# A change to a kernel

A Trainium2 kernel in Tile. Each change is traced through the code before it is run; then its result is given, and at the end why.

## The inputs

From the reference program:

~~~python
kernel_name = 'mk_gnn_resnorm_d2_gnn_r8_4ca959'
~~~

The reference program's inputs, by name, type and shape:

~~~text
x: float32 [1250, 512]
src: int32 [40000]
dst: int32 [40000]
edge_attr_64: float32 [40000, 64]
L0_gnn_ln1_g: float32 [512]
L0_gnn_ln1_b: float32 [512]
L0_gnn_Wl: float32 [512, 512]
L0_gnn_Wr: float32 [512, 512]
L0_gnn_att: float32 [8, 64]
L0_gnn_gat_bias: float32 [512]
L0_gnn_ln2_g: float32 [512]
L0_gnn_ln2_b: float32 [512]
L0_gnn_W1: float32 [512, 2048]
L0_gnn_b1: float32 [2048]
L0_gnn_W2: float32 [2048, 512]
L0_gnn_b2: float32 [512]
L1_gnn_W_e: float32 [64, 512]
L1_gnn_b_e: float32 [512]
L1_gnn_W1: float32 [512, 1024]
L1_gnn_b1: float32 [1024]
L1_gnn_g1: float32 [1024]
L1_gnn_beta1: float32 [1024]
L1_gnn_W2: float32 [1024, 512]
L1_gnn_b2: float32 [512]
L1_gnn_g2: float32 [512]
L1_gnn_beta2: float32 [512]
L1_gnn_eps: float32 []
~~~

## The kernel

This version passes the check below. Parts that the changes do not touch are left out, as marked.

~~~python
from contextlib import ExitStack
import concourse.bass as bass
import concourse.tile as tile
from concourse import mybir
from concourse._compat import with_exitstack
F32 = mybir.dt.float32
BF16 = mybir.dt.bfloat16
I32 = mybir.dt.int32
AF = mybir.ActivationFunctionType
OP = mybir.AluOpType
AX = mybir.AxisListType
PSUM = bass.MemoryType.PSUM
DRAM = bass.MemoryType.DRAM
P = 128
N = 1250
D = 512
HEADS = 8
CH = D // HEADS
# ... lines 19 to 21 left out
KD = D // P
NB = 10
PN = [128] * 9 + [98]
EP, ET = 125, 320
# ... lines 26 to 31 left out
TW = D + 2 * HEADS
BIG = 1e30
LN_EPS = 1e-5
NCH = [(0, 512), (512, 512), (1024, 226)]
@with_exitstack
def general_path(ctx, tc, x, src, dst, edge_attr, ln1_g, ln1_b, Wl, Wr, att, gat_bias,
# ... lines 38 to 65 left out
    const = ctx.enter_context(tc.tile_pool(name="const", bufs=1))
# ... lines 67 to 69 left out
    def row(ap, n, name, pool=const):
# ... lines 71 to 75 left out
    ident = const.tile([P, P], F32, name="ident")
    nc.vector.tensor_scalar(ident, jp, 0.0, None, op0=OP.is_equal)
# ... lines 78 to 87 left out
    ln_eps = const.tile([P, 1], F32, name="ln_eps")
# ... lines 89 to 93 left out
    first = const.tile([P, 3], F32, name="first")
# ... lines 95 to 102 left out
    cols = const.tile([P, 52], F32, name="cols")
    with tc.tile_pool(name="colsp", bufs=1) as cp, tc.tile_pool(name="colsq", bufs=1, space=PSUM) as cq:
        rows = cp.tile([52, P], F32, name="rows")
        at = 0
# ... lines 107 to 109 left out
        pt = cq.tile([P, 52], F32, name="pt")
# ... lines 111 to 119 left out
        nc.scalar.activation(rs, var, AF.Sqrt, bias=ln_eps)
        nc.vector.reciprocal(rs, rs)
    with tc.tile_pool(name="fillp", bufs=1) as fp:
# ... lines 123 to 134 left out
    with ExitStack() as s1:
        wp = s1.enter_context(tc.tile_pool(name="wp", bufs=1))
        np_ = s1.enter_context(tc.tile_pool(name="np", bufs=2))
        nq = s1.enter_context(tc.tile_pool(name="nq", bufs=1, space=PSUM))
# ... lines 139 to 143 left out
        sp = s1.enter_context(tc.tile_pool(name="sp", bufs=1))
        sw = s1.enter_context(tc.tile_pool(name="sw", bufs=1))
        sq = s1.enter_context(tc.tile_pool(name="sq", bufs=2, space=PSUM))
# ... lines 147 to 181 left out
        for t0 in range(0, ET, TG):
# ... lines 183 to 188 left out
            for t1 in range(t0, t0 + TG, 4):
                pr = sq.tile([EP, 4, P], F32, name="pr")
# ... lines 191 to 194 left out
                    same = sw.tile([EP, EP], BF16, name="same")
# ... lines 196 to 219 left out
        rs = np_.tile([P, NB], F32, name="rs", bufs=1)
        inverse_std(rs, mv[:, :, 1])
        for b in range(NB):
# ... lines 223 to 228 left out
            pt = nq.tile([P, KD, P], F32, name="pt1")
            for k in range(KD):
                nc.tensor.transpose(pt[:, k, :pn], h[:pn, k * P:(k + 1) * P], ident[:pn, :pn])
            hT = np_.tile([P, KD, P], F32, name="hT")
            nc.scalar.copy(hT[:, :, :pn], pt[:, :, :pn])
            for w, table in ((wl, xl_t), (wr, xr_t)):
                pm = nq.tile([P, D], F32, name="pm")
# ... lines 236 to 245 left out
    G = 8
    rec_read = None
    att_puts = []
    with ExitStack() as s2:
        ip = s2.enter_context(tc.tile_pool(name="ip", bufs=2))
        ep = s2.enter_context(tc.tile_pool(name="ep", bufs=2))
        eq = s2.enter_context(tc.tile_pool(name="eq", bufs=2, space=PSUM))
# ... lines 253 to 274 left out
        def same_dst(pool, psum, t0, n):
# ... lines 276 to 278 left out
            S = pool.tile([P, 4, P], F32, name="S")
# ... lines 280 to 282 left out
        for g0 in range(0, NT, G):
# ... lines 284 to 287 left out
            for q0 in range(0, g, 4):
# ... lines 289 to 294 left out
                xv = xr[:, :n, :]
# ... lines 296 to 318 left out
            pm = eq.tile([P, G * HEADS], F32, name="pm2", tag="ptr")
# ... lines 320 to 324 left out
            for q0 in range(0, g, 4):
                n = min(4, g - q0)
                t0 = g0 + q0
                S = same_dst(ep, eq, t0, n)
                xv = xl[:, q0:q0 + n, :].rearrange("p t (h c) -> p (t h) c", c=CH)
# ... lines 330 to 333 left out
                for j in range(n):
                    ps = eq.tile([P, D], F32, name="pnum", bufs=3)
# ... lines 336 to 359 left out
    with ExitStack() as s3:
        mp = s3.enter_context(tc.tile_pool(name="mp", bufs=1))
        mw = s3.enter_context(tc.tile_pool(name="mw", bufs=3))
        mq = s3.enter_context(tc.tile_pool(name="mq", bufs=2, space=PSUM))
        part = mp.tile([P, 3, TW + 1], F32, name="part")
# ... lines 365 to 454 left out
    with ExitStack() as s3:
        mp = s3.enter_context(tc.tile_pool(name="mp2", bufs=1))
        mw = s3.enter_context(tc.tile_pool(name="mw2", bufs=3))
        hp = s3.enter_context(tc.tile_pool(name="hp", bufs=2))
        hq = s3.enter_context(tc.tile_pool(name="hq", bufs=2, space=PSUM))
        rs = mp.tile([P, NB], F32, name="rs3")
# ... lines 461 to 463 left out
        for n0, nn in NCH:
            hT = hp.tile([P, KD, 512], F32, name="hT3", bufs=1)
# ... lines 466 to 484 left out
            for b in blocks:
                pn = PN[b]
                o = b * P - n0
                py = hq.tile([P, D], F32, name="py")
# ... lines 489 to 491 left out
                xv = x_sb[:pn, b, :]
# ... lines 493 to 498 left out
        for b in range(NB):
            pn = PN[b]
            xv = x_sb[:pn, b, :]
# ... lines 502 to 506 left out
    vp = ctx.enter_context(tc.tile_pool(name="vp", bufs=1))
# ... lines 508 to 512 left out
    with ExitStack() as s4:
        fp = s4.enter_context(tc.tile_pool(name="fp", bufs=3))
        fq = s4.enter_context(tc.tile_pool(name="fq", bufs=2, space=PSUM))
# ... lines 516 to 518 left out
        for t0 in range(0, NT, 4):
# ... lines 520 to 532 left out
            S = same_dst(fp, fq, t0, n)
# ... lines 534 to 540 left out
            for j in range(n):
                ps = fq.tile([P, D], F32, name="ps5")
# ... lines 543 to 551 left out
    with ExitStack() as s5:
        lp = s5.enter_context(tc.tile_pool(name="lp", bufs=1))
        lw = s5.enter_context(tc.tile_pool(name="lw", bufs=3))
        lq = s5.enter_context(tc.tile_pool(name="lq", bufs=2, space=PSUM))
        own = owners(lp)
        part = lp.tile([P, 3, D], F32, name="part5")
        for c, m in TC:
            nc.sync.dma_start(part[:m, c, :], aggc_t[c * P:c * P + m, :])
        hT = lp.tile([P, KD, N], F32, name="hT5")
# ... lines 561 to 603 left out
        for b in range(NB):
# ... lines 605 to 608 left out
            xv = x_sb[:pn, b, :]
            nc.vector.tensor_add(xv, xv, pt[:pn])
            row_stats(lw, mv, b, xv)
        rs = lp.tile([P, NB], F32, name="rs6")
# ... lines 613 to 619 left out
KB = [44, 40, 37, 35, 33, 32, 31, 29, 27, 25]
KO = [sum(KB[:b]) for b in range(NB)]
# ... lines 622 to 625 left out
CX = CH + 1
LEFT, RIGHT = 20, 44
MID = RIGHT - LEFT
XW = HEADS * CX
CN, GB = 5, 7
GN = 20
ORDER = range(NB - 1, -1, -1)
NEG = 1e38
# ... lines 634 to 638 left out
def gnn_kernel(ctx, tc, x, src, dst, edge_attr, ln1_g, ln1_b, Wl, Wr, att, gat_bias,
# ... lines 640 to 647 left out
    def scatter(table, idx, rows, bound, group):
        s = nc.gpsimd.indirect_dma_start(
            out=table, out_offset=bass.IndirectOffsetOnAxis(ap=idx, axis=0),
            in_=rows, in_offset=None, bounds_check=bound, oob_is_err=False)
        tc.declare_no_dep(s.ins, group=group, reason="rows are unique")
        tc.add_to_no_dep_group(group, s.ins)
        return s
    def gather(rows, table, idx):
        return nc.gpsimd.indirect_dma_start(
            out=rows, out_offset=None, in_=table,
# ... lines 658 to 662 left out
    const = ctx.enter_context(tc.tile_pool(name="const", bufs=1))
    def row(ap, n, name, pool=const):
        t = pool.tile([P, n], F32, name=name)
        nc.sync.dma_start(t, bass.AP(tensor=ap.tensor, offset=ap.offset, ap=[[0, P], [1, n]]))
        return t
    jp = const.tile([P, P], I32, name="jp")
    nc.gpsimd.iota(jp, pattern=[[1, P]], base=0, channel_multiplier=-1)
# ... lines 670 to 677 stand in the diff
            def __getattr__(self, name):
                def call(*args, **kw):
                    ins = getattr(engine, name)(*args, **kw)
                    if latest:
                        tc.add_manual_dep(ins.ins, latest["ins"].ins.name, no_sync, reason="order of the program")
# ... lines 683 to 692 left out
    cols = const.tile([P, 72], F32, name="cols")
# ... lines 694 to 696 left out
    order = const.tile([P, KD, P], F32, name="order")
    wr = const.tile([P, KD, D], F32, name="wr")
    nxr9 = const.tile([P, HEADS, CX], F32, name="nxr9")
    ncols = const.tile([P, 2 * KD], F32, name="ncols")
    src_v = src.rearrange("(e o) -> e o", o=1)
    def to_src(engine, s_f, s_n, b):
        ks = slice(KO[b], KO[b] + KB[b])
# ... lines 704 to 706 left out
    with ExitStack() as s0:
        kl = s0.enter_context(tc.tile_pool(name="kl", bufs=1))
        hT = kl.tile([P, KD, N], F32, name="hT")
        wl = kl.tile([P, KD, D], F32, name="wl")
        hn = kl.tile([P, NB, D], F32, name="hn")
        q_b = kl.tile([P, D], F32, name="q_b")
        so = kl.tile([P, NB, 4], F32, name="so")
        bad = kl.tile([P, 3], F32, name="bad")
        s_n = kl.tile([P, KB[NB - 1]], I32, name="s_n")
        s_f = kl.tile([P, KB[NB - 1]], F32, name="s_f")
        xn = kl.tile([P, D], F32, name="xn")
        xT = kl.tile([P, KD, P], F32, name="xT")
        rT = kl.tile([P, KD, P], F32, name="rT")
        ones = kl.tile([P, P], F32, name="ones")
        xs = [kl.tile([P, HEADS, CX], F32, name=f"xo{b}") for b in range(NB)]
        t = kl.tile([P, HEADS, CH], F32, name="t")
        kp = s0.enter_context(tc.tile_pool(name="kp", bufs=1))
        kq = s0.enter_context(tc.tile_pool(name="kq", bufs=1, space=PSUM))
        lq = s0.enter_context(tc.tile_pool(name="lq", bufs=2, space=PSUM))
        V, A, T = (inorder(e) for e in (nc.vector, nc.scalar, nc.tensor))
# ... lines 727 to 736 left out
        rows = kp.tile([72, P], F32, name="rows")
        at = 0
# ... lines 739 to 753 left out
        V.tensor_scalar(ident, jp, 0.0, None, op0=OP.is_equal)
        V.memset(ones, 1.0)
        V.memset(ln_eps, LN_EPS)
        same = kp.tile([P, 2, P], F32, name="same")
# ... lines 758 to 774 left out
        held = kp.tile([P, 1], F32, name="held")
        V.tensor_scalar(held, free, -1.0, 1.0, op0=OP.mult, op1=OP.add)
        past = kp.tile([P, 1], F32, name="past")
        V.tensor_scalar(past, free, float(KB[0]), None, op0=OP.mult)
# ... lines 779 to 781 left out
        V.tensor_scalar(f_d, ident[:EP, :EP], f_f, None, op0=OP.mult)
        pa = kq.tile([P, KD], F32, name="pa", tag="pka")
        T.transpose(pa, att_r, ident[:KD, :KD])
# ... lines 785 to 789 left out
        V.tensor_scalar(pos, ac, 0.0, None, op0=OP.is_gt)
# ... lines 791 to 799 left out
        line = kp.tile([P, NB], I32, name="line")
# ... lines 801 to 807 left out
        V.tensor_scalar(back_, back_, low_, None, op0=OP.add)
# ... lines 809 to 811 left out
        V.tensor_scalar(flip, rk, float(RIGHT), -2.0, op0=OP.is_ge, op1=OP.mult)
        V.tensor_scalar(sg, pos, 2.0, -1.0, op0=OP.mult, op1=OP.add)
        V.scalar_tensor_tensor(q, flip, 1.0, sg, op0=OP.add, op1=OP.mult)
        V.scalar_tensor_tensor(val, ac, 0.8, q, op0=OP.mult, op1=OP.mult)
        V.tensor_mul(ac, ac, sg)
# ... lines 817 to 823 stand in the diff
        ordering(0, val)
        rs = kp.tile([P, 2, NB], F32, name="rs")
        w_t = kp.tile([P, KD, D], F32, name="w_t")
        def stats(*blocks):
            for b in blocks:
# ... lines 829 to 831 left out
        def root(b0, b1_):
            A.activation(rs[:, 0, b0:b1_], mv[:, b0:b1_, 1], AF.Sqrt, bias=ln_eps)
        def spread(b0, b1_):
            V.reciprocal(rs[:, 0, b0:b1_], rs[:, 0, b0:b1_])
            V.scalar_tensor_tensor(rs[:, 1, b0:b1_], mv[:, b0:b1_, 0], -1.0, rs[:, 0, b0:b1_], op0=OP.mult, op1=OP.mult)
        def normed(engine, *blocks):
            for b in blocks:
                pn = PN[b]
                if engine is V:
                    V.tensor_scalar(hn[:pn, b, :], x_sb[:pn, b, :], mv[:pn, b, 0:1], rs[:pn, 0, b:b + 1],
                                    op0=OP.subtract, op1=OP.mult)
                else:
                    A.activation(hn[:pn, b, :], x_sb[:pn, b, :], AF.Identity,
                                 scale=rs[:pn, 0, b:b + 1], bias=rs[:pn, 1, b:b + 1])
                nc.sync.dma_start(hn_t[b * P:b * P + pn, :], hn[:pn, b, :])
        def turned(n0, nn):
            for k in range(KD):
                pt = lq.tile([P, 512], F32, name="pt1")
                for b in range(n0 // P, (n0 + nn + P - 1) // P):
                    pn = PN[b]
                    T.transpose(pt[:, b * P - n0:b * P - n0 + pn], hn[:pn, b, k * P:(k + 1) * P], ident[:pn, :pn])
                A.activation(hT[:, k, n0:n0 + nn], pt[:, :nn], AF.Identity,
                             scale=cols[:, 52 + k:53 + k], bias=cols[:, 56 + k:57 + k])
        pms = {}
        def product(b):
            pms[b] = pm = lq.tile([P, D], F32, name="pm")
            for k in range(KD):
                T.matmul(pm[:PN[b]], hT[:, k, b * P:b * P + PN[b]], wl[:, k, :], start=(k == 0), stop=(k == KD - 1))
        def taken(b):
            A.copy(xs[b][:PN[b], :, 1:], pms.pop(b)[:PN[b]].rearrange("p (h c) -> p h c", c=CH))
        def lin(*blocks):
            for b in blocks:
                o, pn = xs[b], PN[b]
                V.scalar_tensor_tensor(t[:pn], o[:pn, :, 1:], 0.25, q_b[:pn].rearrange("p (h c) -> p h c", c=CH),
                                       op0=OP.mult, op1=OP.mult)
                V.tensor_reduce(o[:pn, :, 0:1], t[:pn], axis=AX.X, op=OP.add)
                nc.sync.dma_start(xl_t[b * P:b * P + pn, :], o[:pn].rearrange("p h c -> p (h c)"))
# ... lines 869 to 873 left out
            pt = lq.tile([P, KD, P], F32, name="pt1")
# ... lines 875 to 878 left out
        for r in range(KD):
            pm = lq.tile([P, KD, P], F32, name="pm")
# ... lines 881 to 886 left out
        V.scalar_tensor_tensor(t4, all_, float(LEFT), t4, op0=OP.is_lt, op1=OP.add)
        V.scalar_tensor_tensor(t4, all_, float(RIGHT), t4, op0=OP.is_gt, op1=OP.add)
        V.scalar_tensor_tensor(t4, ac, 1e12, t4, op0=OP.is_gt, op1=OP.add)
# ... lines 890 to 894 left out
        pt = kq.tile([P, 72], F32, name="pt", tag="s")
# ... lines 896 to 938 left out
        V.tensor_tensor(d_f, d_i, d2_i, op=OP.is_gt)
# ... lines 940 to 998 left out
        first = kp.tile([P, NB], F32, name="first")
        V.tensor_scalar(first, kb, -1.0, float(E), op0=OP.mult, op1=OP.add)
        zero = kp.tile([1, HEADS, CX], F32, name="zero")
# ... lines 1002 to 1004 left out
        lin(4, 5)
        full = kp.tile([P, NB], F32, name="full")
        sl = so[:, NB - 1, :]
        V.scalar_tensor_tensor(sl[:, 0:1], sl[:, 0:1], held, past, op0=OP.mult, op1=OP.add)
        V.tensor_add(sl[:, 0:1], sl[:, 0:1], sv[:, 0:1])
        V.tensor_tensor(first, first, so[:, :, 0], op=OP.min)
        V.tensor_copy(w_i, first)
        gather(s_n, src_v, w_i[:, NB - 1:NB])
        V.tensor_copy(v_i, so[:, :, 2])
        V.scalar_tensor_tensor(sl[:, 2:3], sl[:, 2:3], held, sv[:, 2:3], op0=OP.mult, op1=OP.add)
        V.tensor_scalar(v_c, so[:, :, 2], float(N - 1), None, op0=OP.min)
        gather(xn, hn_t, v_c[:, NB - 1:NB])
# ... lines 1017 to 1021 left out
        product(7)
        taken(7)
        lin(6)
        skip = kp.tile([P, NB], F32, name="skip")
        V.tensor_sub(skip, so[:, :, 0], first)
        sh = kp.tile([P, NB, KB[0]], F32, name="sh")
        in_ = kp.tile([P, NB, KB[0]], F32, name="in_")
        shape = [P, NB, KB[0]]
        V.tensor_tensor(sh, kk[:, None, :].to_broadcast(shape), skip[:, :, None].to_broadcast(shape), op=OP.subtract)
        V.tensor_tensor(in_, sh, so[:, :, 1:2].to_broadcast(shape), op=OP.is_lt)
        V.scalar_tensor_tensor(ok, sh, 0.0, in_, op0=OP.is_ge, op1=OP.mult)
        lin(7)
        product(8)
        pb = kq.tile([1, 3], F32, name="pb", tag="s")
        T.matmul(pb, ones[:, 0:1], bad, start=True, stop=True)
        to_src(V, s_f, s_n, NB - 1)
        bad1 = kp.tile([1, 1], F32, name="bad1")
# ... lines 1039 to 1044 stand in the diff
        A.copy(sgn, q_b.rearrange("p (h c) -> p h c", c=CH)[:, :, LEFT:RIGHT])
        A.copy(undo, pu_)
        pg = kq.tile([P, KD], F32, name="pg", tag="s")
# ... lines 1048 to 1073 stand in the diff
            fdram = sa.enter_context(tc.tile_pool(name="fdram", bufs=1, space=DRAM))
            xb_t = fdram.tile([N + 1, D], F32, name="xb_t")
            xo_t = fdram.tile([NP, D], F32, name="xo_t")
            eps1 = row(eps, 1, "eps1", fast)
            nc.vector.tensor_scalar(eps1, eps1, 1.0, None, op0=OP.add)
            back = fast.tile([P, P], F32, name="back")
            nc.vector.tensor_scalar(back, jp, float(-V0), None, op0=OP.is_equal)
            lone = fast.tile([P, 1], F32, name="lone")
            nc.vector.tensor_scalar(lone, jp[:, 0:1], float(-VN), -0.1 * BIG, op0=OP.is_le, op1=OP.mult)
            s2 = sa.enter_context(ExitStack())
            early = {}
# ... lines 1085 to 1090 stand in the diff
        ap = s1.enter_context(tc.tile_pool(name="ap", bufs=1))
        sp = s1.enter_context(tc.tile_pool(name="sp", bufs=3))
        bp = s1.enter_context(tc.tile_pool(name="bp", bufs=1))
        aq = s1.enter_context(tc.tile_pool(name="aq", bufs=1, space=PSUM))
        V, A, T, G = (inorder(e) for e in (nc.vector, nc.scalar, nc.tensor, nc.gpsimd))
        def get(rows, table, idx):
            return G.indirect_dma_start(out=rows, out_offset=None, in_=table,
                                        in_offset=bass.IndirectOffsetOnAxis(ap=idx, axis=0))
        def heads(t):
            return t.rearrange("p (h c) -> p h c", c=CH)
        none = bp.tile([1, D], F32, name="none", tag="t")
        V.memset(none, -NEG)
        nc.sync.dma_start(xb_t[N:N + 1, :], none)
        low = ap.tile([P, HEADS], F32, name="low")
        V.memset(low, -0.1 * BIG)
        be_b = row(b_e, D, "be_b", ap)
        b2_1 = ap.tile([1, D], F32, name="b2_1")
# ... lines 1108 to 1113 stand in the diff
            for k in range(KD):
                after(nc.sync.dma_start(w1[:, k, :], W1[k * P:(k + 1) * P, :]), [ins], "behind the first gathers")
            for f in range(0, FF // P, 4):
                after(nc.sync.dma_start(w2[:, f:f + 4, :], W2[f * P:(f + 4) * P, :].rearrange("(f p) d -> p f d", p=P)),
                      [ins], "behind the first gathers")
        def normed_of(b):
            blk = dict(b=b, xn=bp.tile([P, D], F32, name="xn"))
            get(blk["xn"], hn_t, v_c[:, b:b + 1])
            return blk
        def slots_of(b):
# ... lines 1124 to 1126 left out
            for _ in range(3):
                yield
            to_src(V, s_f[:, 0:KB[b]], s_n[:, 0:KB[b]], b)
        def rows_of(blk):
            blk["xx"] = bp.tile([P, D], F32, name="xx", bufs=3)
            get(blk["xx"], x, v_c[:, blk["b"]:blk["b"] + 1])
        def place():
            yield "late"
            while held["ps"] == 2:
                yield
                yield "late"
            held["ps"] += 1
        def xr_of(blk):
            yield from place()
            pt = aq.tile([P, KD, P], F32, name="pt1", tag="pu", bufs=4)
            for k in range(KD):
                T.transpose(pt[:, k, :], blk["xn"][:, k * P:(k + 1) * P], ident)
            yield
            xT = bp.tile([P, KD, P], F32, name="xT", tag="t")
            for k in range(KD):
                A.activation(xT[:, k, :], pt[:, k, :], AF.Identity,
                             scale=ncols[:, k:k + 1], bias=ncols[:, KD + k:KD + k + 1])
            held["ps"] -= 1
            yield from place()
            pm = aq.tile([P, D], F32, name="pm", tag="pu", bufs=4)
# ... lines 1152 to 1158 stand in the diff
        def wr_order():
            w_t = w1[:, 0, :].rearrange("p (k d) -> p k d", k=KD)
            yield "late"
            pts = []
            for k in range(KD):
                pts.append(aq.tile([P, KD, P], F32, name="pt1", tag="pu", bufs=4))
                for r in range(KD):
                    T.transpose(pts[k][:, r, :], wr[:, r, k * P:(k + 1) * P], ident)
            yield
            for k in range(KD):
                A.copy(w_t[:, k, :], pts[k].rearrange("p r n -> p (r n)"))
            yield "late"
            pms = []
            for r in range(KD):
                pms.append(aq.tile([P, KD, P], F32, name="pm", tag="pu", bufs=4))
                for k in range(KD):
                    T.matmul(pms[r][:, k, :], w_t[:, k, r * P:(r + 1) * P], order[:, k, :], start=True, stop=True)
            yield
# ... lines 1177 to 1183 stand in the diff
            V.bn_stats(st, t)
            V.bn_aggr(mv, st)
            rs = sp.tile([P, 2], F32, name="rs")
            A.activation(rs[:, 0:1], mv[:, 1:2], AF.Sqrt, bias=ln_eps)
            yield
            V.reciprocal(rs[:, 0:1], rs[:, 0:1])
            V.scalar_tensor_tensor(rs[:, 1:2], mv[:, 0:1], -1.0, rs[:, 0:1], op0=OP.mult, op1=OP.mult)
            A.activation(o, t, AF.Identity, scale=rs[:, 0:1], bias=rs[:, 1:2])
        def head_of(blk):
            acc = blk["acc"]
            if "xx" not in blk:
                rows_of(blk)
            yield from place()
            pt = aq.tile([P, KD, P], F32, name="pt3", tag="pu", bufs=4)
            for k in range(KD):
                T.transpose(pt[:, k, :], acc[:, k * P:(k + 1) * P], ident)
            yield
            aT = bp.tile([P, KD, P], F32, name="aT")
            for k in range(KD):
                A.activation(aT[:, k, :], pt[:, k, :], AF.Identity, bias=gcols[:, k:k + 1])
            held["ps"] -= 1
            yield
            yield from place()
            px = aq.tile([P, KD, P], F32, name="px", tag="pu", bufs=4)
            for k in range(KD):
                T.matmul(px[:, k, :], aT[:, k, :], undo[:, k, :], start=True, stop=True)
            for _ in range(3):
                yield
            V.tensor_add(acc, px.rearrange("p k n -> p (k n)"), blk["xx"])
            held["ps"] -= 1
            held["head"] = 0
            while held["h"]:
                yield
            held["h"] = 1
            h = bp.tile([P, D], F32, name="h")
            yield from norm(blk["acc"], h)
            y = blk["xx"]
            V.tensor_add(y, y, blk["acc"])
            held["acc"] -= 1
            while held["hT"] == 2:
                yield
            held["hT"] += 1
            yield from place()
            pt = aq.tile([P, KD, P], F32, name="pt2", tag="pu", bufs=4)
            for k in range(KD):
                T.transpose(pt[:, k, :], h[:, k * P:(k + 1) * P], ident)
            held["h"] = 0
            yield
            hT = bp.tile([P, KD, P], F32, name="hT", bufs=2)
            for k in range(KD):
                A.activation(hT[:, k, :], pt[:, k, :], AF.Identity,
                             scale=cols[:, 60 + k:61 + k], bias=cols[:, 64 + k:65 + k])
# ... lines 1236 to 1242 stand in the diff
            for f in range(nf + 3):
                if f < nf:
                    pus.append(aq.tile([P, P], F32, name="pu", tag="pu", bufs=4))
                    for k in range(KD):
                        T.matmul(pus[f], w1[:, k, f * P:(f + 1) * P], hT[:, k, :], start=(k == 0), stop=(k == KD - 1))
                if 0 < f <= nf:
                    uTs.append(bp.tile([P, P], F32, name="uT", bufs=4))
                    A.activation(uTs[f - 1], pus[f - 1], AF.Gelu, bias=cols[:, f - 1:f])
                if f == nf:
                    held["hT"] -= 1
                    if not b:
                        A.activation(sp.tile([P, 1], F32, name="none_"), ln_eps, AF.Sqrt)
                if f >= 3:
                    T.matmul(py, uTs[f - 3], w2[:, f - 3, :], start=False, stop=(f == nf + 2))
                yield
            others.append(end_of(b, y, py))
# ... lines 1259 to 1264 stand in the diff
            nc.sync.dma_start(xo_t[b * P:(b + 1) * P, :], xo)
            xb = order.rearrange("p k n -> p (k n)")
            V.tensor_add(xb, xo, be_b)
            for _ in range(4 if b else 0):
                yield
# ... lines 1270 to 1272 left out
            tc.declare_no_dep(s.ins, group="xb", reason="rows are unique")
# ... lines 1274 to 1280 left out
        def step_others():
            if done and not held["head"]:
                held["head"] = 1
                others.append(head_of(done.pop(0)))
            for t in list(others):
                step(t)
        def step_lates():
            todo = list(lates)
            lates.clear()
# ... lines 1290 to 1296 stand in the diff
        def drain(what, most):
            while held[what] > most:
                step_others()
                part()
                step_lates()
        def scores(g, c):
            c0, cn = g["cuts"][c]
            xg = gp.tile([P, CN, XW], F32, name="xg")
            for j in range(cn):
                at = KO[g["b"]] + g["k0"] + c0 + j
                get(xg[:, j, :], xl_t, src_i[:, at:at + 1])
            z = ap.tile([P, CN, XW], F32, name="z")
            z4, x4 = (t.rearrange("p n (h c) -> p n h c", c=CX)[:, :cn] for t in (z, xg))
            nxr = g["blk"]["nxr"]
            for op, c_, d_ in ((OP.max, 0, RIGHT + 1), (OP.min, RIGHT + 1, CX)):
                V.tensor_tensor(z4[:, :, :, c_:d_], x4[:, :, :, c_:d_],
                                nxr[:, None, :, c_:d_].to_broadcast([P, cn, HEADS, d_ - c_]), op=op)
            zm = z4[:, :, :, LEFT + 1:RIGHT + 1]
            V.tensor_tensor(zm, zm, sgn[:, None, :, :].to_broadcast([P, cn, HEADS, MID]), op=OP.mult)
            V.tensor_reduce(g["S"][:, c0:c0 + cn, :].rearrange("p n h -> p (n h)"),
                            z[:, :cn, :].rearrange("p n (h c) -> p (n h) c", c=CX), axis=AX.X, op=OP.add)
            g["xg"].append(xg)
        def softmax(g):
            n, S, blk = g["n"], g["S"], g["blk"]
            m_old = blk["m"]
            m = sp.tile([P, HEADS], F32, name="m")
            V.tensor_reduce(m, S[:, :n, :].rearrange("p n h -> p h n"), axis=AX.X, op=OP.max)
            V.tensor_tensor(m, m, m_old, op=OP.max)
            V.tensor_copy(S[:, n, :], m_old)
            blk["m"] = m
            g["w"] = w = sp.tile([P, GN + 1, HEADS], F32, name="w")
            V.tensor_tensor(S[:, :n + 1, :], S[:, :n + 1, :], m[:, None, :].to_broadcast([P, n + 1, HEADS]),
                            op=OP.subtract)
            A.activation(w[:, :n + 1, :], S[:, :n + 1, :], AF.Exp)
# ... lines 1331 to 1357 stand in the diff
                drain("acc", 2)
                held["acc"] += 1
                blk["den"] = gd
                blk["acc"] = bp.tile([P, D], F32, name="acc", bufs=3)
                ins = A.copy(blk["acc"], pacc)
                if g["b"] == ORDER[0]:
                    load_ffn(ins)
                return
            acc = blk["acc"]
            den = sp.tile([P, HEADS], F32, name="den")
            V.tensor_mul(den, blk["den"], r)
            V.tensor_add(den, den, gd)
            blk["den"] = den
            if not g["last"]:
                V.tensor_mul(heads(acc), heads(acc), r[:, :, None].to_broadcast([P, HEADS, CH]))
                V.tensor_add(acc, acc, pacc)
                return
            rd = sp.tile([P, 2, HEADS], F32, name="rd")
            V.tensor_scalar(rd[:, 0, :], den, 1e-16, None, op0=OP.add)
            V.reciprocal(rd[:, 0, :], rd[:, 0, :])
            V.tensor_mul(rd[:, 1, :], rd[:, 0, :], r)
            if g["b"] == NB - 1:
                V.tensor_mul(heads(acc), heads(acc), r[:, :, None].to_broadcast([P, HEADS, CH]))
                V.tensor_add(acc, acc, pacc)
                pa = aq.tile([P, D], F32, name="pa", tag="pu", bufs=4)
                T.matmul(pa, back, acc, start=True, stop=True)
                pd = aq.tile([P, 2, HEADS], F32, name="pd", tag="pu", bufs=4)
                T.matmul(pd[:, 0, :], back, den, start=True, stop=True)
                T.matmul(pd[:, 1, :], back, blk["m"], start=True, stop=True)
                over["acc"] = ap.tile([P, D], F32, name="oacc")
                A.copy(over["acc"], pa)
                over["den"] = ap.tile([P, HEADS], F32, name="oden")
                A.copy(over["den"], pd[:, 0, :])
                over["m"] = ap.tile([P, HEADS], F32, name="om")
                A.activation(over["m"], pd[:, 1, :], AF.Identity, bias=lone)
                V.tensor_mul(heads(acc), heads(acc), rd[:, 0, :, None].to_broadcast([P, HEADS, CH]))
            else:
                V.tensor_mul(heads(acc), heads(acc), rd[:, 1, :, None].to_broadcast([P, HEADS, CH]))
                t = bp.tile([P, D], F32, name="t")
                V.tensor_mul(heads(t), heads(pacc), rd[:, 0, :, None].to_broadcast([P, HEADS, CH]))
                V.tensor_add(acc, acc, t)
            done.append(blk)
        over = {}
        groups = []
        for b in ORDER:
            cuts = [(0, 20), (20, 16), (36, 8)] if b == 0 else parts(KB[b], GN)
            for k0, n in cuts:
                groups.append(dict(b=b, k0=k0, n=n, first=(k0 == 0), last=(k0 + n == KB[b]), cuts=parts(n, CN), xg=[]))
        groups[0]["cuts"] = [(0, 2)] + [(2 + a, k) for a, k in parts(groups[0]["n"] - 2, CN)]
        blk = dict(b=ORDER[0], nxr=nxr9)
        before = merging = ahead = weighing = None
        for i, g in enumerate(groups):
            if g["first"]:
                if i:
                    blk, ahead = ahead, None
                blk["m"] = low
                if g["b"] == 0:
                    drain("acc", 2)
# ... lines 1416 to 1422 stand in the diff
                if c == nc_ - 1:
                    softmax(g)
                if c == 0:
                    if not i:
# ... lines 1427 to 1441 stand in the diff
                quota = 4 if ready else 3
                for _ in range(todo):
# ... lines 1444 to 1459 stand in the diff
            part()
            step_lates()
        return V, A, T
    def begin(s2, early):
        er = s2.enter_context(tc.tile_pool(name="er", bufs=1, side="right"))
        early["ep"] = ep = s2.enter_context(tc.tile_pool(name="ep", bufs=2, side="right"))
# ... lines 1466 to 1483 left out
    def second(s2, early, xb_t, xo_t, eps1, back, V, A, T):
        vp = s2.enter_context(tc.tile_pool(name="vp", bufs=1))
        v1, v2, we, ep = (early[k] for k in ("v1", "v2", "we", "ep"))
        x_out = vp.tile([P, NB, D], F32, name="x_out")
        hT = vp.tile([P, KD, N], F32, name="hT5")
        z1 = vp.tile([P, 2 * KD, N], F32, name="z1")
        ready = {3: [(0, 512), (1152, N - 1152)], 6: [(512, 384)], 7: [(896, P)], 8: [(1024, P)]}
        order_ = [c for b in sorted(ready) for c in ready[b]]
        st1 = vp.tile([P, 2 * KD, len(order_), 6], F32, name="st1")
        lw = s2.enter_context(tc.tile_pool(name="lw2", bufs=2))
        lq = s2.enter_context(tc.tile_pool(name="lq2", bufs=1, space=PSUM))
        def first_dense(c, pool=None, T=nc.tensor, A=nc.scalar, V=nc.vector):
            n0, nn = c
            i = order_.index(c)
            for f in range(2 * KD):
                pz = (pool or lq).tile([P, 512], F32, name="pz")
                for k in range(KD):
                    T.matmul(pz[:, :nn], v1[:, k, f * P:(f + 1) * P], hT[:, k, n0:n0 + nn],
# ... lines 1502 to 1505 left out
        with ExitStack() as s3:
            xp_ = s3.enter_context(tc.tile_pool(name="xsp", bufs=9))
            eq = s3.enter_context(tc.tile_pool(name="eq", bufs=2, space=PSUM))
            hq = s3.enter_context(tc.tile_pool(name="hq", bufs=1, space=PSUM))
            pend = {u: ea for u, ea in zip(spans, early["features"])}
            def turn(b, e0, en, c0, cn, act=nc.scalar):
                at = spans.index((b, e0, en))
# ... lines 1513 to 1528 left out
            def edges(b, at0, cn, eaT, pd):
                for j in range(0, cn, 2):
# ... lines 1531 to 1538 left out
                    xv = xs[:, :m, :]
# ... lines 1540 to 1559 left out
            for n, (b, e0, en, c0, cn) in enumerate(units):
# ... lines 1561 to 1567 left out
                ahead = turn(*units[n + 1], nc.scalar if n else A) if n + 1 < len(units) else None
# ... lines 1569 to 1583 left out
        lp = s2.enter_context(tc.tile_pool(name="lp", bufs=1))
# ... lines 1585 to 1615 left out
        def add_back(f, i):
# ... lines 1617 to 1623 left out
            xv = x_out[:, full[0]:full[0] + nb, f * P:(f + 1) * P]
            V.tensor_add(xv, xv, pt[:, :nb, :])
            for b in blocks:
                pn = PN[b]
                if pn < P:
                    xv = x_out[:pn, b, f * P:(f + 1) * P]
# ... lines 1630 to 1642 left out
        rs = lp.tile([P, NB], F32, name="rs6")
# ... lines 1644 to 1689 left out
~~~

## The check

Each version is built for the chip and then run in the instruction-level simulator with its race detector on. The run must end, and the outputs must be finite and agree with the reference within bounds. A version can fail by a data race, a semaphore race, a deadlock, NaN or inf, wrong values, a read of memory that it has not written, or a refusal by the build. The simulator fills memory that was never written with NaN and refuses most reads of bytes that still belong to an earlier tile. Tile gives a tile its slot at its first write; tiles of one tag take their slots in the order in which the code first writes them, while other ready work may be reordered; a deadlock over slots is found when the kernel is built.

## Change 1, to the kernel above

~~~diff
--- before.py
+++ after.py
@@ -670,8 +670,7 @@
     ident = const.tile([P, P], F32, name="ident")
     ln_eps = const.tile([P, 1], F32, name="ln_eps")
     def inverse_std(rs, var):
-        nc.scalar.activation(rs, var, AF.Sqrt, bias=ln_eps[:rs.shape[0]])
-        nc.vector.reciprocal(rs, rs)
+        nc.gpsimd.tensor_scalar(rs, var, LN_EPS, -0.5, op0=OP.add, op1=OP.pow)
     def inorder(engine):
         latest = {}
         class Kept:
@@ -817,7 +816,7 @@
         V.tensor_scalar(t4, ac, 1e-12, None, op0=OP.is_lt)
         V.tensor_add(val, val, t4)
         V.tensor_scalar(rk, rk, low_, None, op0=OP.subtract)
-        orders = [order, *(kl.tile([P, KD, P], F32, name=f"order{i}") for i in range(2))]
+        orders = [order, *(kp.tile([P, KD, P], F32, name=f"order{i}") for i in range(2))]
         def ordering(i, v):
             for k in range(KD):
                 V.tensor_scalar(orders[i][:, k, :], jp, rk[:, k:k + 1], v[:, k:k + 1], op0=OP.is_equal, op1=OP.mult)
@@ -1039,6 +1038,26 @@
         V.tensor_reduce(bad1, pb, axis=AX.X, op=OP.max)
         V.tensor_scalar(flag, bad1, 1.0, None, op0=OP.min)
         taken(8)
+        pt = lq.tile([P, KD, P], F32, name="pt1")
+        for k in range(KD):
+            T.transpose(pt[:, k, :], xn[:, k * P:(k + 1) * P], ident)
+        A.mul(ncols, cols[:, 52:60], -1.0)
+        for k in range(KD):
+            A.activation(xT[:, k, :], pt[:, k, :], AF.Identity,
+                         scale=ncols[:, k:k + 1], bias=ncols[:, KD + k:KD + k + 1])
+        product(9)
+        taken(9)
+        lin(8, 9)
+        V.memset(nxr9[:, :, 0:1], -NEG)
+        pr = lq.tile([P, KD, P], F32, name="pt1")
+        for r in range(KD):
+            for k in range(KD):
+                T.matmul(pr[:, r, :], wr[:, k, r * P:(r + 1) * P], xT[:, k, :], start=(k == 0), stop=(k == KD - 1))
+        A.copy(rT, pr)
+        pm = lq.tile([P, KD, P], F32, name="pm")
+        for r in range(KD):
+            T.matmul(pm[:, r, :], rT[:, r, :], order[:, r, :], start=True, stop=True)
+        A.copy(nxr9[:, :, 1:], pm.rearrange("p k n -> p (k n)").rearrange("p (h c) -> p h c", c=CH))
         pu_ = lq.tile([P, KD, P], F32, name="pt1")
         for k in range(KD):
             T.transpose(pu_[:, k, :], orders[2][:, k, :], ident)
@@ -1048,26 +1067,6 @@
         for k in range(KD):
             T.matmul(pg[:, k:k + 1], order[:, k, :], cols[:, 68 + k:69 + k], start=True, stop=True)
         A.copy(gcols, pg)
-        A.mul(ncols, cols[:, 52:60], -1.0)
-        product(9)
-        taken(9)
-        lin(8, 9)
-        pt = lq.tile([P, KD, P], F32, name="pt1")
-        for k in range(KD):
-            T.transpose(pt[:, k, :], xn[:, k * P:(k + 1) * P], ident)
-        for k in range(KD):
-            A.activation(xT[:, k, :], pt[:, k, :], AF.Identity,
-                         scale=ncols[:, k:k + 1], bias=ncols[:, KD + k:KD + k + 1])
-        V.memset(nxr9[:, :, 0:1], -NEG)
-        pr = lq.tile([P, KD, P], F32, name="pt1")
-        for r in range(KD):
-            for k in range(KD):
-                T.matmul(pr[:, r, :], wr[:, k, r * P:(r + 1) * P], xT[:, k, :], start=(k == 0), stop=(k == KD - 1))
-        A.copy(rT, pr)
-        pm = lq.tile([P, KD, P], F32, name="pm")
-        for r in range(KD):
-            T.matmul(pm[:, r, :], rT[:, r, :], order[:, r, :], start=True, stop=True)
-        A.copy(nxr9[:, :, 1:], pm.rearrange("p k n -> p (k n)").rearrange("p (h c) -> p h c", c=CH))
     def short_path():
         with ExitStack() as sa:
             fast = sa.enter_context(tc.tile_pool(name="fast", bufs=1))
@@ -1085,6 +1084,7 @@
             with ExitStack() as s1:
                 V, A, T = attention(s1, xb_t, xo_t, back, lone, lambda: begin(s2, early))
             second(s2, early, xb_t, xo_t, eps1, back, V, A, T)
+    H2 = P // 2
     def attention(s1, xb_t, xo_t, back, lone, follow):
         sg = s1.enter_context(ExitStack())
         gp = sg.enter_context(tc.tile_pool(name="gp", bufs=GB, side="right"))
@@ -1108,6 +1108,8 @@
         nc.sync.dma_start(b2_1, b2[None, :])
         one = ap.tile([1, P], F32, name="one")
         V.memset(one, 1.0)
+        fold = ap.tile([P, H2], F32, name="fold")
+        V.tensor_add(fold, ident[:, 0:H2], ident[:, H2:P])
         w1 = ap.tile([P, KD, FF], F32, name="w1")
         w2 = ap.tile([P, FF // P, D], F32, name="w2")
         def load_ffn(ins):
@@ -1152,7 +1154,7 @@
             for k in range(KD):
                 T.matmul(pm, xT[:, k, :], wr[:, k, :], start=(k == 0), stop=(k == KD - 1))
             yield
-            blk["nxr"] = nxr = bp.tile([P, HEADS, CX], F32, name="nxr", bufs=2)
+            blk["nxr"] = nxr = bp.tile([P, HEADS, CX], F32, name="nxr") if blk["b"] % 2 == 0 else nxr9
             A.copy(nxr[:, :, 1:], heads(pm))
             held["ps"] -= 1
             V.memset(nxr[:, :, 0:1], -NEG)
@@ -1177,7 +1179,7 @@
             for r in range(KD):
                 A.copy(wr[:, r, :], pms[r].rearrange("p k n -> p (k n)"))
         done, ready, going, others, lates = [], [], [], [], []
-        held = dict(acc=0, hT=0, head=0, h=0, ps=0)
+        held = dict(acc=0, hT=0, head=0, h=0, ps=0, py=0)
         def norm(t, o):
             mv = sp.tile([P, 2], F32, name="mv2")
             st = sp.tile([P, 6], F32, name="st2")
@@ -1236,7 +1238,8 @@
             held["ps"] -= 1
             ready.append((blk["b"], y, hT))
         def body_of(b, y, hT):
-            py = aq.tile([P, D], F32, name="py", bufs=2)
+            py = aq.tile([P, D], F32, name="py")
+            held["py"] = 1
             nf = FF // P
             pus, uTs = [], []
             T.matmul(py, one, b2_1, start=True, stop=False)
@@ -1259,6 +1262,7 @@
         def end_of(b, y, py):
             yield
             V.tensor_add(y, y, py)
+            held["py"] = 0
             xo = bp.tile([P, D], F32, name="xo")
             yield from norm(y, xo)
             yield
@@ -1290,7 +1294,7 @@
             for t in todo:
                 step(t)
         def part():
-            if not going and ready:
+            if not going and ready and not held["py"]:
                 going.append(body_of(*ready.pop(0)))
             if going and next(going[0], 0) == 0:
                 going.pop()
@@ -1331,27 +1335,44 @@
         def row_of(g, j):
             c = [i for i, (c0, cn) in enumerate(g["cuts"]) if c0 <= j < c0 + cn][0]
             return g["xg"][c][:, j - g["cuts"][c][0], :].rearrange("p (h c) -> p h c", c=CX)[:, :, 1:]
-        def add_up(g, j):
-            T.matmul(heads(g["pacc"]), ident, row_of(g, j), start=(j == 0), stop=(j == g["n"] - 1))
+        def add_up(g, j, i):
+            row = row_of(g, j)
+            for k in range(2):
+                r = slice(k * H2, k * H2 + H2)
+                T.matmul(heads(g["sums"][i * H2:i * H2 + H2, k, :]), ident[r, r], row[r], start=not g["at"][i],
+                         stop=g["at"][i] == g["rows"][i] - 1)
+            g["at"][i] += 1
         def weigh(g):
             w, n = g["w"], g["n"]
             g["gd"] = gd = sp.tile([P, HEADS], F32, name="gd")
             V.tensor_reduce(gd, w[:, :n, :].rearrange("p n h -> p h n"), axis=AX.X, op=OP.add)
-            g["pacc"] = aq.tile([P, D], F32, name="pacc", bufs=2)
+            g["sums"] = aq.tile([P, 2, D], F32, name="sums")
+            g["at"], g["rows"] = [0, 0], [sum((cn + 1 - i) // 2 for _, cn in g["cuts"]) for i in range(2)]
             for c, (c0, cn) in enumerate(g["cuts"]):
                 na = 1 if g is groups[-1] else (cn + c % 2) // 2
                 xv = g["xg"][c][:, na:cn, :].rearrange("p n (h c) -> p n h c", c=CX)[:, :, :, 1:]
                 V.tensor_mul(xv, xv, w[:, c0 + na:c0 + cn, :, None].to_broadcast([P, cn - na, HEADS, CH]))
-                for j in range(c0, c0 + cn):
-                    if j < c0 + na:
-                        xv = row_of(g, j)
-                        for h in range(HEADS):
-                            A.activation(xv[:, h, :], xv[:, h, :], AF.Copy, scale=w[:, j, h:h + 1])
+                for j in range(c0, c0 + na):
+                    xv = row_of(g, j)
+                    for h in range(HEADS):
+                        A.activation(xv[:, h, :], xv[:, h, :], AF.Copy, scale=w[:, j, h:h + 1])
                     if g["quota"] > 0:
                         g["quota"] -= 1
                         part()
-                    add_up(g, j)
+                while g["quota"] > 0:
+                    g["quota"] -= 1
+                    part()
+                for j in range(cn):
+                    add_up(g, c0 + j // 2 if j % 2 else c0 + cn - 1 - j // 2, j % 2)
                 yield
+        def taken(g):
+            g["ab"] = [bp.tile([P, D], F32, name="ab0", tag="xn"), bp.tile([P, D], F32, name="ab1")]
+            for k in range(2):
+                A.copy(g["ab"][k], g["sums"][:, k, :])
+        def folded(g):
+            g["pacc"] = pacc = aq.tile([P, D], F32, name="pacc")
+            for k in range(2):
+                T.matmul(pacc[k * H2:k * H2 + H2, :], fold, g["ab"][k], start=True, stop=True)
         def merge(g):
             blk, r, gd, pacc = g["blk"], g["w"][:, g["n"], :], g["gd"], g["pacc"]
             if "acc" not in blk:
@@ -1416,7 +1437,7 @@
                     held["acc"] += 1
                     blk.update(over)
             g["blk"] = blk
-            g["S"] = sp.tile([P, GN + 1, HEADS], F32, name="S")
+            g["S"] = sp.tile([P, GN + 1, HEADS], F32, name="S", bufs=2)
             nc_ = len(g["cuts"])
             for c in range(nc_):
                 scores(g, c)
@@ -1427,15 +1448,18 @@
                         others.append(wr_order())
                     if g["first"] and g["b"] != ORDER[-1]:
                         others.append(slots_of(g["b"] - 1))
-                        ahead = normed_of(g["b"] - 1)
                     if g is groups[-1]:
                         rows_of(blk)
                     weighing = weigh(before) if before else None
                 if c == min(1, nc_ - 1) and merging:
                     merge(merging)
+                if c == 1 and g["first"] and g["b"] != ORDER[-1]:
+                    ahead = normed_of(g["b"] - 1)
                 if c == 2 and g["first"] and ahead:
                     others.append(xr_of(ahead))
                 step_others()
+                if c == 0 and merging:
+                    taken(merging)
                 todo = 0
                 if weighing:
                     todo = len(before["cuts"]) - c if c == nc_ - 1 else 1
@@ -1444,16 +1468,22 @@
                     before["quota"] = quota
                     next(weighing, 0)
                     quota = before["quota"]
+                if c == 0 and merging:
+                    folded(merging)
                 for _ in range(quota):
                     part()
                 step_lates()
             merging, before = before, g
+        taken(merging)
+        folded(merging)
         merge(merging)
         before["quota"] = 0
         for _ in weigh(before):
             pass
         sg.close()
         follow()
+        taken(before)
+        folded(before)
         merge(before)
         while going or done or ready or others:
             step_others()
~~~

### Trace

1. The hunks, in order.
- `inverse_std`: Sqrt plus reciprocal become one GpSimd `tensor_scalar` with add and pow; `rs`, `var`.
- `orders`: `order0` and `order1` move from pool `kl` to pool `kp`.
- The `nxr9` block moves ahead of `pu_` and `pg`; PSUM tags `pt1` and `pm` of `lq`, `ncols`, `xT`, `rT`.
- Its old place is removed.
- `H2 = 64`.
- New tile `fold` [128, 64] in `ap`.
- `nxr` has one slot for even blocks; odd blocks reuse `nxr9`.
- New key `held["py"]`, `py` cut to one bank, set in `body_of`, cleared in `end_of`, tested in `part`.
- `add_up` splits into 64x64 tiles writing `sums` [128, 2, 512]; `weigh` is reordered; new `taken` (tiles `ab0` with tag `xn`, `ab1`) and `folded` (`pacc`, one bank).
- `S` gets `bufs=2`.
- `normed_of` moves from c == 0 to c == 1; `taken` and `folded` are called at c == 0 and at the tail.

2. `inverse_std`. Are the operands legal for GpSimd? The printed `rs` tiles come from SBUF pools (`np_`, `mp`, `lp`, `kp`, `sp`), and the printed `mv` tile comes from `sp`, so no PSUM operand appears. (var + eps)^-0.5 equals the old value. On whether GpSimd accepts pow, the Trainium skill does not say; this stays open as a build risk.

3. The moved prologue block. `xn` is filled by `gather(xn, hn_t, v_c[:, NB - 1:NB])`, which stands earlier. `ncols` is written by `A.mul(ncols, ...)` before the activations that read it. Tag `pt1` has two slots and its tiles `pt`, `pr`, `pu_` are each read before the third is written. `kp` and `kl` both live in `s0`, so `orders[2]` is still alive for `pu_`. Sound.

4. PSUM banks of `aq`: `pu` 4, `py` 1, `sums` 4 KiB per partition = 2, `pacc` 1. The total is 8, the same as the old 4 + 2 + 2. SBUF gains `fold` 256 B and `ab1` 2048 B, and loses one `nxr` slot (2080 B) and one `S` slot (672 B), so it shrinks.

5. `add_up` geometry. For row tile k and column tile i, lhsT is `ident[r, r]` and rhs is `row[r]`, both starting at partition 64k. The output is partitions 64i to 64i+63 of bank k. Do two row tiles share a bank? The Trainium skill, PSUM — Partial Sum Buffer, says that different row tiles may not access one bank at once while column tiles may. Row tile 0 writes `sums[:, 0, :]` and row tile 1 writes `sums[:, 1, :]`; each slice is 512 fp32, a whole bank. The banks differ.

6. Do the start flags clear another group? The same page gives the zero region as the bank times the quadrants written. Group (i=0, k) covers quadrants 0 and 1 of bank k, and group (i=1, k) covers quadrants 2 and 3. `start=not g["at"][i]` is true for both k on the first row of parity i, because `at[i]` rises after the k loop. The four regions are disjoint.

7. Row coverage. For cn = 5, j = 0..4 gives rows c0+4, c0, c0+3, c0+1, c0+2 with i = 0, 1, 0, 1, 0. For cn = 2 it gives c0+1, c0; for cn = 4 it gives c0+3, c0, c0+2, c0+1. Each row is added once. Parity 0 takes (cn+1)//2 rows and parity 1 takes cn//2, which matches `(cn + 1 - i) // 2`, so `stop` lands on the last row. Every group has a cut of at least 2, so both halves are written before `A.copy(g["ab"][k], ...)` reads 128 partitions. All weighting (`V.tensor_mul` on rows na..cn, activations on rows 0..na) precedes the adds.

8. The fold. `sums[64i+m, k]` is the parity-i sum for node 64k+m. `fold[p, m]` is 1 at p = m and p = m+64. So `pacc[64k+m] = ab[k][m] + ab[k][m+64]`, the full sum for node 64k+m. Both matmuls contract over 128 rows and write different quadrants of one bank. The two inputs of `V.tensor_add(fold, ...)` start at partition 0. The arithmetic agrees with the old `pacc`.

9. The single `sums` slot. Group i-1 is weighed during iteration i; at the last cut `todo = len(before["cuts"]) - c` finishes it when that number is positive. `parts` is left out. With cuts of at most 5: block 0 runs 4, 4, 2 cuts, so the last group has todo 1, then 4-1 = 3, total 4. At c == 0 of iteration i+1, `taken(merging)` is issued before `next(weighing, 0)` writes the next `sums`, and `weigh` is a generator that creates nothing earlier. TensorE order is add_up(new) then `folded`; the adds need only the ScalarE copies, which stand earlier. No cycle forms.

10. The single `pacc` slot. It is written at c == 0 and read by `merge` at c == 1 of the same iteration (every group has at least two cuts when n is at least 8). The next write is one iteration later. At the tail the order is `taken`, `folded`, `merge`, `weigh`, then again `taken`, `folded`, `merge`, so each reader precedes the next writer.

11. Tag `xn`, one slot, shared with `ab0`. In a first group: `ab0` is written and read at c == 0, `xn` is gathered at c == 1, and `xr_of` starts at c == 2. Must its transposes be issued before the next `taken`? Otherwise the next `ab0` copy blocks ScalarE while TensorE holds adds that need it. At c == 2 `step_others` reaches `yield "late"`, and `step_lates` in the same trip issues the transposes unless `held["ps"] == 2`. First groups of blocks 9 to 1 have 12 or more rows, hence three or more cuts. `step` is left out, so a stall on `ps` over the last cuts cannot be run by hand. `ps` falls again one step after each taking, which makes such a stall short.

12. `nxr`. Block 7 writes `nxr9` during the first group of block 8, after the last `scores` of block 9 was issued. Block 6 takes the `bp` slot during block 7, after the scores of block 8. The alternation behaves as two buffers, and `V.memset(nxr[:, :, 0:1], -NEG)` rewrites column 0.

13. `py`. `held["py"] = 1` is set on the first step of `body_of` and cleared only after `V.tensor_add(y, y, py)`. `end_of` sits in `others`, which `drain` and the final loop both step, so the flag clears. `S` with two slots: its last reader is the Exp in `softmax` of the same iteration, so two suffice.

14. Weighing. No printed line gives a certain fault. Open points are the acceptance of pow on GpSimd (a refusal by the build) and a late `xr_of` against the next `ab0` (a deadlock), both merely possible. The riskiest new access is the four tiled groups in `sums`, closed by the output slice `g["sums"][i * H2:i * H2 + H2, k, :]`, which gives each row tile its own bank. The version is expected to pass.

Verdict before the run: it passes the check (chance of passing: 66 in 100).

### Result

The version passed the check. It also gave the right result on a Trainium2 chip.

## Why change 1 passed

A near version deadlocked:

~~~text
DeadlockException: Deadlock detected!
Tile xT_1289 (needed by I-1290, InstActivation from kernel.py::679) is waiting for a slot of tag 't' of pool 'bp' (bufs=1); all of that tag's slots are held by ab0_1282.
Tile xg_1536 (needed by I-1539, InstDMACopy from kernel.py::679) is waiting for a slot of tag 'xg' (without tag= or offset=, a tile's tag is its name) of pool 'gp' (bufs=7); all of that tag's slots are held by xg_1088, xg_1150, xg_1203, xg_1264, xg_1330, xg_1408, xg_1469.
If the tiles on a line above must be live at the same time, raise bufs= for their tag or give some of them another tag.
  line 1715, in kernel: with _tile.TileContext(nc) as tc:
~~~

From that version to this one:

~~~diff
--- before.py
+++ after.py
@@ -1367,5 +1367,5 @@
                 yield
         def taken(g):
-            g["ab"] = [bp.tile([P, D], F32, name="ab0", tag="t"), bp.tile([P, D], F32, name="ab1")]
+            g["ab"] = [bp.tile([P, D], F32, name="ab0", tag="xn"), bp.tile([P, D], F32, name="ab1")]
             for k in range(2):
                 A.copy(g["ab"][k], g["sums"][:, k, :])
@@ -1449,15 +1449,16 @@
                     if g["first"] and g["b"] != ORDER[-1]:
                         others.append(slots_of(g["b"] - 1))
-                        ahead = normed_of(g["b"] - 1)
                     if g is groups[-1]:
                         rows_of(blk)
                     weighing = weigh(before) if before else None
-                    if merging:
-                        taken(merging)
                 if c == min(1, nc_ - 1) and merging:
                     merge(merging)
+                if c == 1 and g["first"] and g["b"] != ORDER[-1]:
+                    ahead = normed_of(g["b"] - 1)
                 if c == 2 and g["first"] and ahead:
                     others.append(xr_of(ahead))
                 step_others()
+                if c == 0 and merging:
+                    taken(merging)
                 todo = 0
                 if weighing:
~~~

The weakest place is the single slot that `ab0` borrows. The deciding rule comes from the message and the code: a tile gets no slot until the holder's last reader has run, and `inorder` keeps `A` and `T` in program order.

In the near version `ab0` had tag `t`, like `xT`, and `taken(merging)` stood before `step_others()`. That call stepped `xr_of`, whose activation I-1290 needed the slot held by ab0_1282. Only the matmul in `folded` frees it. The message names that wait; the rest of the cycle is likely this: `folded` stands on TensorE behind `add_up`, which needs the weighting activations of `weigh`, and those stand on ScalarE behind I-1290. The `xg` line follows, because the blocked adds release no `xg` slot. The build finds this, so nothing reaches a chip.

The passing version holds by `tag="xn"` and `if c == 1 and g["first"]`. `ab0` is written and folded at c == 0, `xn` is gathered at c == 1, and its transposes are issued from c == 2, ahead of the next `taken`. With the gather left at c == 0, `ab0` would wait for transposes queued behind `folded` (not run). Before the change there was no `ab0` to hold tag `t` against `xT`.

The trace in hindsight. The forecast was right. Step 11 decided it, tracing `ab0` and `xn` through one slot.

- Step 9, "need only the ScalarE copies": the adds also need the `V.tensor_mul` and activations of `weigh`, the edge the near version likely hung on.
- Step 11, "falls again one step after each taking": `px` in `head_of` holds `ps` for three yields.
- Step 12, "during the first group of block 8": transposes at c == 2, `xT` one cut later, `nxr` another cut later, so the second group.

Steps 9 and 11 rested on the unprinted `parts` and `step`; step 2 cited `np_` and `mp` of `general_path`. The build settles the late `xr_of` doubt.

To carry over. When a new tile borrows a one-slot tag in a kernel whose engines are kept in program order, list every write of that tag that can be issued between the tile's write and its last reader. Then check whether that reader stands behind work queued after such a write.
